# Adaptive layer-norm block: causal rotary attention and expert-choice feed-forward

A Trainium2 kernel in Tile, and a series of changes to it. Each change is traced through the code, then its result is given.

The kernel first computes the modulation vectors into DRAM, then runs causal attention for each batch, then an expert feed-forward that gathers rows of `out`, transforms them and scatters them back. Since `rope_tables(L, 16)` fills tiles of width `DH`, D is 256, and since `project(b)` has the halves `[0]` and `[1]`, NC is 2, so L is 1024, NT is 8 and TC is 4. In attention, `maxima` puts the negated row maximum of the scores into one extra row of `qT`, which meets a row of ones in `kT`, so that `attend` gets shifted scores directly; a ones column in `v` yields the softmax denominator. `weave` interleaves the steps of `attend` with the next group's `maxima` and the next batch's `prepare`, and `project` applies the output matrix and stores the rows. Dependencies between engines are tracked by Tile, and a tile keeps its slot until every access to it has been made.

## The inputs

The reference program's inputs, by name, type and shape:

~~~text
L0_attn_x: float32 [16, 1024, 256]
L0_attn_ln_gamma: float32 [256]
L0_attn_ln_beta: float32 [256]
L0_attn_Wq: float32 [256, 256]
L0_attn_bq: float32 [256]
L0_attn_Wk: float32 [256, 256]
L0_attn_bk: float32 [256]
L0_attn_Wv: float32 [256, 256]
L0_attn_bv: float32 [256]
L0_attn_Wo: float32 [256, 256]
L0_attn_bo: float32 [256]
L0_ffn_combine_weights: float32 [2048, 8]
L0_ffn_top_idx: int32 [512, 8]
L0_ffn_W1: float32 [8, 256, 1024]
L0_ffn_b1: float32 [8, 1024]
L0_ffn_W2: float32 [8, 1024, 256]
L0_ffn_b2: float32 [8, 256]
L0_c: float32 [16, 256]
L0_wmod: float32 [256, 1536]
~~~

## The kernel

This version passes the check below.

~~~python
from contextlib import ExitStack
import numpy as np
import concourse.bass as bass
import concourse.tile as tile
from concourse import mybir
from concourse.bass import ts
from concourse.masks import make_identity
from concourse._compat import with_exitstack
F32 = mybir.dt.float32
BF16 = mybir.dt.bfloat16
I32 = mybir.dt.int32
AF = mybir.ActivationFunctionType
ALU = mybir.AluOpType
AX = mybir.AxisListType
P = 128
EPS = 1e-5
NEG = -1e30
def weave(main, *others):
    main = list(main)
    others = [list(o) for o in others]
    done = [0] * len(others)
    for n, step in enumerate(main):
        step()
        for k, o in enumerate(others):
            while done[k] < len(o) * (n + 1) // len(main):
                o[done[k]]()
                done[k] += 1
@with_exitstack
def adaln_block_kernel(
    ctx: ExitStack,
    tc: tile.TileContext,
    x: bass.AP,
    ln_gamma: bass.AP,
    ln_beta: bass.AP,
    Wq: bass.AP,
    bq: bass.AP,
    Wk: bass.AP,
    bk: bass.AP,
    Wv: bass.AP,
    bv: bass.AP,
    Wo: bass.AP,
    bo: bass.AP,
    combine: bass.AP,
    top_idx: bass.AP,
    W1: bass.AP,
    b1: bass.AP,
    W2: bass.AP,
    b2: bass.AP,
    cT: bass.AP,
    wmod: bass.AP,
    rope_cos: bass.AP,
    rope_sin: bass.AP,
    out: bass.AP,
):
    nc = tc.nc
    B, L, D = x.shape
    H = 16
    DH = D // H
    KC = D // P
    NT = L // P
    GH = 4
    NG = H // GH
    W = 32
    QC = 512
    NC = L // QC
    TC = QC // P
    scale = 1.0 / float(np.sqrt(DH))
    const = ctx.enter_context(tc.tile_pool(name="const", bufs=1))
    dram = ctx.enter_context(tc.tile_pool(name="dram", bufs=1, space=bass.MemoryType.DRAM))
    ident = const.tile([P, P], F32, name="ident")
    make_identity(nc, ident)
    eps = const.tile([P, NT], F32, name="eps")
    nc.vector.memset(eps, EPS)
    mhalf = const.tile([P, NT], F32, name="mhalf")
    nc.vector.memset(mhalf, -0.5)
    mod_a = dram.tile([B, 3 * D], F32, name="mod_a")
    mod_b = dram.tile([B, 3 * D], F32, name="mod_b")
    with tc.tile_pool(name="mod", bufs=1) as mp, tc.tile_pool(
        name="mod_ps", bufs=2, space=bass.MemoryType.PSUM
    ) as mps:
        c_sb = mp.tile([P, KC, B], F32, name="c_sb")
        nc.sync.dma_start(out=c_sb, in_=cT.rearrange("(k p) b -> p k b", p=P))
        wm = mp.tile([P, KC, 6 * D], F32, name="wm")
        nc.sync.dma_start(out=wm, in_=wmod.rearrange("(k p) n -> p k n", p=P))
        sg = mp.tile([P, KC, B], F32, name="sg")
        nc.scalar.activation(sg, c_sb, AF.Sigmoid)
        nc.vector.tensor_mul(sg, sg, c_sb)
        mod = mp.tile([B, 6 * D], F32, name="mod")
        for n in range(6 * D // 512):
            ps = mps.tile([B, 512], F32, name="ps")
            for k in range(KC):
                nc.tensor.matmul(
                    ps, lhsT=sg[:, k, :], rhs=wm[:, k, ts(n, 512)], start=(k == 0), stop=(k == KC - 1)
                )
            nc.scalar.copy(mod[:, ts(n, 512)], ps)
        for half, dst in ((0, mod_a), (1, mod_b)):
            o = half * 3 * D
            m3 = mod[:, o : o + 3 * D]
            sc, g = m3[:, D : 2 * D], m3[:, 2 * D : 3 * D]
            nc.vector.tensor_scalar_add(sc, sc, 1.0)
            sign = mp.tile([B, D], F32, name="sign")
            nc.vector.tensor_scalar(sign, g, 0.0, 2.0, ALU.is_ge, ALU.mult)
            nc.vector.tensor_scalar_add(sign, sign, -1.0)
            mag = mp.tile([B, D], F32, name="mag")
            nc.vector.tensor_mul(mag, g, sign)
            nc.vector.tensor_scalar_max(mag, mag, 0.25)
            nc.vector.tensor_mul(g, mag, sign)
            nc.sync.dma_start(out=dst[:, :], in_=m3)
    with ExitStack() as actx:
        wts = actx.enter_context(tc.tile_pool(name="wts", bufs=1))
        two = actx.enter_context(tc.tile_pool(name="two", bufs=2))
        wk = actx.enter_context(tc.tile_pool(name="wk", bufs=2))
        ps_s = actx.enter_context(tc.tile_pool(name="ps_s", bufs=3, space=bass.MemoryType.PSUM))
        ps_1 = actx.enter_context(tc.tile_pool(name="ps_1", bufs=1, space=bass.MemoryType.PSUM))
        wqk_sb = wts.tile([P, KC, 2 * D], F32, name="wqk_sb")
        wv_sb = wts.tile([P, KC, D], F32, name="wv_sb")
        wo_sb = wts.tile([P, KC, D], F32, name="wo_sb")
        for dst, src in (
            (wqk_sb[:, :, 0:D], Wq),
            (wqk_sb[:, :, D : 2 * D], Wk),
            (wv_sb[:, :, :], Wv),
            (wo_sb[:, :, :], Wo),
        ):
            nc.sync.dma_start(out=dst, in_=src.rearrange("(k p) n -> p k n", p=P))
        bqk_bc = wts.tile([P, 2 * D], F32, name="bqk_bc")
        bv_bc = wts.tile([P, D], F32, name="bv_bc")
        bo_bc = wts.tile([P, D], F32, name="bo_bc")
        for dst, src in (
            (bqk_bc[:, 0:D], bq),
            (bqk_bc[:, D : 2 * D], bk),
            (bv_bc[:, :], bv),
            (bo_bc[:, :], bo),
        ):
            nc.sync.dma_start(out=dst, in_=src.partition_broadcast(P))
        gam = wts.tile([P, KC], F32, name="gam")
        nc.sync.dma_start(out=gam, in_=ln_gamma)
        bet = wts.tile([P, KC], F32, name="bet")
        nc.sync.dma_start(out=bet, in_=ln_beta)
        cos = wts.tile([P, NT, DH], F32, name="cos")
        nc.sync.dma_start(out=cos, in_=rope_cos)
        sin = wts.tile([P, NT, DH], F32, name="sin")
        nc.sync.dma_start(out=sin, in_=rope_sin)
        identb = wts.tile([P, P], BF16, name="identb")
        nc.vector.tensor_copy(identb, ident)
        masks = []
        for sign in (1, -1):
            m = wts.tile([P, P], BF16, name=f"mask{sign}", tag=f"mask{sign}")
            nc.gpsimd.memset(m, 0.0)
            nc.gpsimd.affine_select(
                out=m,
                in_=m,
                compare_op=ALU.is_ge,
                fill=NEG,
                base=0,
                pattern=[[-sign, P]],
                channel_multiplier=sign,
            )
            masks.append(m)
        cmask, cmaskT = masks
        qk_pads, m_pads, v_pads = [], [], []
        for n in range(2):
            t = wts.tile([P, 2 * H, W], F32, name=f"qk_pad{n}", tag=f"qk_pad{n}")
            nc.gpsimd.memset(t, 0.0)
            nc.vector.memset(t[:, H:, DH : DH + 1], 1.0)
            qk_pads.append(t)
        for n in range(2):
            t = wts.tile([P, NT, GH, W], F32, name=f"m_pad{n}", tag=f"m_pad{n}")
            nc.gpsimd.memset(t, 0.0)
            m_pads.append(t)
            t = wts.tile([P, NT, H, W], F32, name=f"v_pad{n}", tag=f"v_pad{n}")
            nc.gpsimd.memset(t, 0.0)
            nc.vector.memset(t[:, :, :, DH : DH + 1], 1.0)
            v_pads.append(t)
        S = [dict() for _ in range(B)]
        def load(b):
            s = S[b]
            s["x"] = two.tile([P, NT, D], F32, name=f"x_{b}", tag="x")
            nc.sync.dma_start(out=s["x"], in_=x[b].rearrange("(t p) d -> p t d", p=P))
            s["mod"] = two.tile([P, 3, D], F32, name=f"mod_{b}", tag="mod")
            nc.sync.dma_start(
                out=s["mod"].rearrange("p a d -> p (a d)"),
                in_=mod_a[b, :].partition_broadcast(P),
            )
        def stats(src, name):
            st = wk.tile([P, TC, 6], F32, name=f"st_{name}", tag=f"st_{name}")
            mv = wk.tile([P, TC, 2], F32, name=f"mv_{name}", tag=f"mv_{name}")
            for i in range(TC):
                nc.vector.bn_stats(st[:, i, :], src[:, i, :])
                nc.vector.bn_aggr(mv[:, i, :], st[:, i, :])
            r = wk.tile([P, TC], F32, name=f"rstd_{name}", tag=f"rstd_{name}")
            nc.gpsimd.tensor_tensor(r, mv[:, :, 1], eps[:, :TC], ALU.add)
            nc.gpsimd.tensor_tensor(r, r, mhalf[:, :TC], ALU.pow)
            return mv, r
        def norm(dst, src, mv, rstd):
            for i in range(TC):
                nc.vector.tensor_scalar(
                    dst[:, i, :], src[:, i, :], mv[:, i, 0:1], rstd[:, i : i + 1], ALU.subtract, ALU.mult
                )
        def step_h(b, half):
            s = S[b]
            h = wk.tile([P, TC, D], F32, name=f"h_{b}_{half}", tag="h")
            s["h", half] = h
            mv, rstd = stats(s["x"][:, ts(half, TC), :], "x")
            norm(h, s["x"][:, ts(half, TC), :], mv, rstd)
            bc = [P, TC, D]
            nc.gpsimd.tensor_tensor(h, h, s["mod"][:, 1:2, :].to_broadcast(bc), ALU.mult)
            nc.gpsimd.tensor_tensor(h, h, s["mod"][:, 0:1, :].to_broadcast(bc), ALU.add)
        def step_xn(b, half):
            s = S[b]
            h = s["h", half]
            xnT = wk.tile([P, KC, QC], F32, name=f"xnT_{b}_{half}", tag="xnT", bufs=1)
            s["xnT"] = xnT
            mv, rstd = stats(h, "h")
            xn = wk.tile([P, TC, D], F32, name=f"xn_{b}_{half}", tag="xn", bufs=1)
            norm(xn, h, mv, rstd)
            for k in range(KC):
                pt = ps_1.tile([P, TC, P], F32, name=f"ptx_{b}_{half}_{k}", tag="misc")
                for i in range(TC):
                    nc.tensor.transpose(pt[:, i, :], xn[:, i, ts(k, P)], ident)
                nc.scalar.activation(
                    xnT[:, k, :],
                    pt.rearrange("p t q -> p (t q)"),
                    AF.Identity,
                    bias=bet[:, k : k + 1],
                    scale=gam[:, k : k + 1],
                )
            xh = s["x"][:, ts(half, TC), :]
            bc = [P, TC, D]
            nc.gpsimd.tensor_tensor(h, h, bo_bc[:, None, :].to_broadcast(bc), ALU.add)
            nc.gpsimd.tensor_tensor(h, h, s["mod"][:, 2:3, :].to_broadcast(bc), ALU.mult)
            nc.gpsimd.tensor_tensor(xh, xh, h, ALU.add)
        def step_qkv(b, t):
            s = S[b]
            if t == 0:
                s["qT"] = two.tile([P, NG, L], F32, name=f"qT_{b}", tag="qT")
                s["kT"] = two.tile([P, NG, L], F32, name=f"kT_{b}", tag="kT")
                s["v"] = v_pads[b % 2]
            xt = s["xnT"]
            pq = ps_1.tile([P, 2 * D], F32, name=f"pq_{b}_{t}", tag="misc")
            for k in range(KC):
                nc.tensor.matmul(
                    pq, lhsT=xt[:, k, ts(t % TC, P)], rhs=wqk_sb[:, k, :], start=(k == 0), stop=(k == KC - 1)
                )
            qk = wk.tile([P, 2 * H, DH], F32, name=f"qk_{b}_{t}", tag="qk")
            nc.vector.tensor_tensor(qk.rearrange("p h d -> p (h d)"), pq, bqk_bc, ALU.add)
            pv = ps_1.tile([P, D], F32, name=f"pv_{b}_{t}", tag="misc")
            for k in range(KC):
                nc.tensor.matmul(
                    pv, lhsT=xt[:, k, ts(t % TC, P)], rhs=wv_sb[:, k, :], start=(k == 0), stop=(k == KC - 1)
                )
            nc.vector.tensor_tensor(
                s["v"][:, t, :, 0:DH],
                pv.rearrange("p (h d) -> p h d", d=DH),
                bv_bc.rearrange("p (h d) -> p h d", d=DH),
                ALU.add,
            )
            tc_ = wk.tile([P, 2 * H, DH], F32, name=f"tc_{b}_{t}", tag="tc")
            nc.vector.tensor_tensor(
                tc_, qk, cos[:, t : t + 1, :].to_broadcast([P, 2 * H, DH]), ALU.mult
            )
            tsn = wk.tile([P, 2 * H, DH], F32, name=f"tsn_{b}_{t}", tag="tsn", bufs=1)
            for e in range(2):
                nc.gpsimd.tensor_tensor(
                    tsn[:, :, e::2],
                    qk[:, :, 1 - e :: 2],
                    sin[:, t : t + 1, e::2].to_broadcast([P, 2 * H, DH // 2]),
                    ALU.mult,
                )
            pad = qk_pads[(b * NT + t) % len(qk_pads)]
            nc.gpsimd.tensor_tensor(pad[:, :, 0:DH], tc_, tsn, ALU.add)
            for n, dst in ((0, s["qT"]), (1, s["kT"])):
                pt = ps_1.tile([P, NG, P], F32, name=f"pt_{b}_{t}_{n}", tag="misc")
                for g in range(NG):
                    h0 = n * H + g * GH
                    nc.tensor.transpose(
                        pt[:, g, :], pad[:, h0 : h0 + GH, :].rearrange("p h c -> p (h c)"), ident
                    )
                nc.scalar.copy(dst[:, :, ts(t, P)], pt)
        def prepare(b):
            steps = [lambda: load(b)]
            steps += [lambda half=half: step_h(b, half) for half in range(NC)]
            for half in range(NC):
                steps.append(lambda half=half: step_xn(b, half))
                steps += [lambda t=t: step_qkv(b, t) for t in range(half * TC, half * TC + TC)]
            return steps
        def maxima(b, G):
            s = S[b]
            mp = m_pads[(b * NG + G) % 2]
            def block(i, pair):
                qT, kT = s["qT"], s["kT"]
                n_c = (i * P) // QC + 1
                dst = mp[:, i, 2 * pair : 2 * pair + 2, DH]
                if n_c > 1:
                    parts = wk.tile([P, n_c, 2], F32, name=f"mx_{b}_{G}_{i}_{pair}", tag="mx", bufs=4)
                for c in range(n_c):
                    w = min(QC, (i + 1) * P - c * QC)
                    diag = c == n_c - 1
                    sc = ps_s.tile([P, 2, QC], F32, name=f"m_{b}_{G}_{i}_{pair}_{c}", tag="s")
                    for hh in range(2):
                        r = W * (2 * pair + hh)
                        nc.tensor.matmul(
                            sc[:, hh, 0:w],
                            lhsT=qT[r : r + W, G, ts(i, P)],
                            rhs=kT[r : r + W, G, c * QC : c * QC + w],
                            start=True,
                            stop=not diag,
                        )
                    if diag:
                        for hh in range(2):
                            nc.tensor.matmul(
                                sc[:, hh, w - P : w], lhsT=identb, rhs=cmask, start=False, stop=True
                            )
                    nc.vector.tensor_reduce(
                        dst if n_c == 1 else parts[:, c, :],
                        sc[:, :, 0:w],
                        AX.X,
                        ALU.max,
                        negate=True,
                    )
                for c in range(1, n_c):
                    nc.vector.tensor_tensor(
                        dst if c == n_c - 1 else parts[:, 0, :], parts[:, 0, :], parts[:, c, :], ALU.min
                    )
            def place(c):
                pt = ps_1.tile([P, TC, P], F32, name=f"pm_{b}_{G}_{c}", tag="misc")
                for k in range(TC):
                    nc.tensor.transpose(
                        pt[:, k, :], mp[:, c * TC + k, :, :].rearrange("p h c -> p (h c)"), ident
                    )
                q = s["qT"][:, G, ts(c, QC)]
                nc.vector.tensor_tensor(q, pt.rearrange("p t q -> p (t q)"), q, ALU.add)
            steps = []
            for c in range(NC):
                for i in range(c * TC, c * TC + TC):
                    steps += [lambda i=i, pair=pair: block(i, pair) for pair in range(2)]
                steps.append(lambda c=c: place(c))
            return steps
        def attend(b, G):
            s = S[b]
            acc = {}
            def block(c, j):
                qT, kT, v = s["qT"], s["kT"], s["v"]
                q0 = max(c * QC, j * P)
                w = (c + 1) * QC - q0
                last = (c + 1) * TC - 1
                diag = j * P >= c * QC
                if j == 0:
                    acc[c] = ps_1.tile([P, QC], F32, name=f"o_{b}_{G}_{c}", tag="acc")
                for pair in range(2):
                    sc = ps_s.tile([P, 2, QC], F32, name=f"s_{b}_{G}_{c}_{j}_{pair}", tag="s")
                    for hh in range(2):
                        r = W * (2 * pair + hh)
                        nc.tensor.matmul(
                            sc[:, hh, 0:w],
                            lhsT=kT[r : r + W, G, ts(j, P)],
                            rhs=qT[r : r + W, G, q0 : q0 + w],
                            start=True,
                            stop=not diag,
                        )
                    if diag:
                        for hh in range(2):
                            nc.tensor.matmul(
                                sc[:, hh, 0:P], lhsT=identb, rhs=cmaskT, start=False, stop=True
                            )
                    p = wk.tile([P, 2, QC], F32, name=f"p_{b}_{G}_{c}_{j}_{pair}", tag="p", bufs=3)
                    nc.scalar.activation(p[:, :, 0:w], sc[:, :, 0:w], AF.Exp, scale=scale)
                    for hh in range(2):
                        g = 2 * pair + hh
                        nc.tensor.matmul(
                            acc[c][W * g : W * (g + 1), QC - w : QC],
                            lhsT=v[:, j, G * GH + g, :],
                            rhs=p[:, hh, 0:w],
                            start=(j == 0),
                            stop=(j == last),
                        )
            def finish(c):
                if G == 0 and c == 0:
                    s["o"] = wk.tile([P, NT, D], F32, name=f"o_{b}", tag="o", bufs=1)
                oT = wk.tile([P, QC], F32, name=f"oT_{b}_{G}_{c}", tag="oT")
                nc.scalar.copy(oT, acc[c])
                pt = ps_1.tile([P, TC, P], F32, name=f"po_{b}_{G}_{c}", tag="misc")
                for k in range(TC):
                    nc.tensor.transpose(pt[:, k, :], oT[:, ts(k, P)], ident)
                p4 = pt.rearrange("p t (g c) -> p t g c", c=W)
                rden = wk.tile([P, TC, GH], F32, name=f"rden_{b}_{G}_{c}", tag="rden")
                nc.vector.reciprocal(rden, p4[:, :, :, DH])
                for k in range(TC):
                    nc.vector.tensor_tensor(
                        s["o"][:, c * TC + k, G * GH * DH : (G + 1) * GH * DH].rearrange(
                            "p (g d) -> p g d", d=DH
                        ),
                        p4[:, k, :, 0:DH],
                        rden[:, k, :, None].to_broadcast([P, GH, DH]),
                        ALU.mult,
                    )
            steps = []
            for c in range(NC):
                steps += [lambda c=c, j=j: block(c, j) for j in range((c + 1) * TC)]
                steps.append(lambda c=c: finish(c))
            return steps
        def project(b):
            s = S[b]
            def half_(c):
                oT = wk.tile([P, KC, QC], F32, name=f"onT_{b}_{c}", tag="onT", bufs=1)
                for k in range(KC):
                    pt = ps_1.tile([P, TC, P], F32, name=f"pn_{b}_{c}_{k}", tag="misc")
                    for i in range(TC):
                        nc.tensor.transpose(pt[:, i, :], s["o"][:, c * TC + i, ts(k, P)], ident)
                    nc.scalar.copy(oT[:, k, :], pt.rearrange("p t q -> p (t q)"))
                for u in range(TC // 2):
                    t0 = c * TC + 2 * u
                    po = ps_1.tile([P, 2, D], F32, name=f"pw_{b}_{t0}", tag="misc")
                    for i in range(2):
                        for k in range(KC):
                            nc.tensor.matmul(
                                po[:, i, :],
                                lhsT=oT[:, k, ts(2 * u + i, P)],
                                rhs=wo_sb[:, k, :],
                                start=(k == 0),
                                stop=(k == KC - 1),
                            )
                    y = wk.tile([P, 2, D], F32, name=f"y_{b}_{t0}", tag="y")
                    nc.vector.tensor_tensor(
                        y, po, s["mod"][:, 2:3, :].to_broadcast([P, 2, D]), ALU.mult
                    )
                    nc.gpsimd.tensor_tensor(y, y, s["x"][:, t0 : t0 + 2, :], ALU.add)
                    nc.sync.dma_start(
                        out=out[b * L + t0 * P : b * L + (t0 + 2) * P, :].rearrange(
                            "(t p) d -> p t d", p=P
                        ),
                        in_=y,
                    )
            return [lambda c=c: half_(c) for c in range(NC)]
        for step in prepare(0) + maxima(0, 0):
            step()
        for b in range(B):
            nxt = prepare(b + 1) if b + 1 < B else []
            third = -(-len(nxt) // (NG - 1))
            for G in range(NG):
                main = attend(b, G)
                if G == 0 and b > 0:
                    main.insert(2, project(b - 1)[1])
                if G + 1 < NG:
                    weave(main, maxima(b, G + 1), nxt[G * third : (G + 1) * third])
                else:
                    main.insert(TC + 4, project(b)[0])
                    weave(main, maxima(b + 1, 0) if b + 1 < B else [])
        project(B - 1)[1]()
    C, E = top_idx.shape
    FF = W1.shape[2]
    NF = FF // P
    NCT = C // P
    N = combine.shape[0]
    shift = L.bit_length() - 1
    assert L == 1 << shift
    idx_pool = ctx.enter_context(tc.tile_pool(name="idx_pool", bufs=1))
    fw = ctx.enter_context(tc.tile_pool(name="fw", bufs=2))
    fk = ctx.enter_context(tc.tile_pool(name="fk", bufs=2))
    fps = ctx.enter_context(tc.tile_pool(name="fps", bufs=2, space=bass.MemoryType.PSUM))
    idx = idx_pool.tile([P, NCT, E], I32, name="idx")
    nc.sync.dma_start(out=idx, in_=top_idx.rearrange("(t p) e -> p t e", p=P))
    bidx = idx_pool.tile([P, NCT, E], I32, name="bidx")
    nc.vector.tensor_single_scalar(bidx, idx, shift, ALU.arith_shift_right)
    widx = idx_pool.tile([P, NCT, E], I32, name="widx")
    nc.vector.tensor_scalar_min(widx, idx, float(N - 1))
    idxf = idx_pool.tile([P, NCT, E], F32, name="idxf")
    nc.vector.tensor_copy(idxf, idx)
    b1_sb = idx_pool.tile([P, E, NF], F32, name="b1_sb")
    nc.sync.dma_start(out=b1_sb, in_=b1)
    def gather(dst, table, index):
        nc.gpsimd.indirect_dma_start(
            out=dst,
            out_offset=None,
            in_=table,
            in_offset=bass.IndirectOffsetOnAxis(ap=index, axis=0),
        )
    xg = idx_pool.tile([P, E, NCT, D], F32, name="xg")
    for e in range(E):
        for t in range(NCT):
            gather(xg[:, e, t, :], out[:, :], idx[:, t, e : e + 1])
    for e in range(E):
        w1_sb = fw.tile([P, KC, FF], F32, name=f"w1_{e}", tag="w1")
        nc.sync.dma_start(out=w1_sb, in_=W1[e].rearrange("(k p) f -> p k f", p=P))
        w2_sb = fw.tile([P, NF, D], F32, name=f"w2_{e}", tag="w2")
        nc.sync.dma_start(out=w2_sb, in_=W2[e].rearrange("(k p) d -> p k d", p=P))
        b2_bc = fw.tile([P, D], F32, name=f"b2_{e}", tag="b2")
        nc.sync.dma_start(out=b2_bc, in_=b2[e].partition_broadcast(P))
        modg = fw.tile([P, NCT, 3 * D], F32, name=f"modg_{e}", tag="modg")
        cw = fw.tile([P, NCT, E], F32, name=f"cw_{e}", tag="cw")
        for t in range(NCT):
            gather(modg[:, t, :], mod_b[:, :], bidx[:, t, e : e + 1])
            gather(cw[:, t, :], combine[:, :], widx[:, t, e : e + 1])
        xe = xg[:, e, :, :]
        mv = fk.tile([P, NCT, 2], F32, name=f"fmv_{e}", tag="fmv")
        for t in range(NCT):
            st = fk.tile([P, 6], F32, name=f"fst_{e}_{t}", tag="fst")
            nc.vector.bn_stats(st, xe[:, t, :])
            nc.vector.bn_aggr(mv[:, t, :], st)
        rstd = fk.tile([P, NCT], F32, name=f"frstd_{e}", tag="frstd")
        nc.gpsimd.tensor_tensor(rstd, mv[:, :, 1], eps[:, :NCT], ALU.add)
        nc.gpsimd.tensor_tensor(rstd, rstd, mhalf[:, :NCT], ALU.pow)
        hn = fk.tile([P, NCT, D], F32, name=f"hn_{e}", tag="hn")
        for t in range(NCT):
            nc.vector.tensor_scalar(
                hn[:, t, :], xe[:, t, :], mv[:, t, 0:1], rstd[:, t : t + 1], ALU.subtract, ALU.mult
            )
        nc.vector.tensor_tensor(hn, hn, modg[:, :, D : 2 * D], ALU.mult)
        nc.vector.tensor_tensor(hn, hn, modg[:, :, 0:D], ALU.add)
        hT = fk.tile([P, KC, C], F32, name=f"hT_{e}", tag="hT")
        for k in range(KC):
            pt = fps.tile([P, NCT, P], F32, name=f"fpt_{e}_{k}", tag="fpt")
            for t in range(NCT):
                nc.tensor.transpose(pt[:, t, :], hn[:, t, ts(k, P)], ident)
            nc.vector.tensor_copy(hT[:, k, :], pt.rearrange("p t q -> p (t q)"))
        gT = fk.tile([P, NF, C], F32, name=f"gT_{e}", tag="gT")
        for f in range(NF):
            ph = fps.tile([P, C], F32, name=f"ph_{e}_{f}", tag="ph")
            for k in range(KC):
                nc.tensor.matmul(
                    ph, lhsT=w1_sb[:, k, ts(f, P)], rhs=hT[:, k, :], start=(k == 0), stop=(k == KC - 1)
                )
            nc.scalar.activation(
                gT[:, f, :], ph, AF.Gelu_apprx_tanh, bias=b1_sb[:, e, f : f + 1]
            )
        for t in range(NCT):
            po = fps.tile([P, D], F32, name=f"fo_{e}_{t}", tag="fo")
            for f in range(NF):
                nc.tensor.matmul(
                    po, lhsT=gT[:, f, ts(t, P)], rhs=w2_sb[:, f, :], start=(f == 0), stop=(f == NF - 1)
                )
            y = fk.tile([P, D], F32, name=f"fy_{e}_{t}", tag="fy")
            nc.vector.tensor_tensor(y, po, b2_bc, ALU.add)
            nc.vector.scalar_tensor_tensor(
                y, y, cw[:, t, e : e + 1], modg[:, t, 2 * D : 3 * D], ALU.mult, ALU.mult
            )
            pi = fps.tile([P, P], F32, name=f"pi_{e}_{t}", tag="fpt")
            nc.tensor.transpose(pi, idxf[:, t, e : e + 1].to_broadcast([P, P]), ident)
            same = fk.tile([P, P], F32, name=f"same_{e}_{t}", tag="same")
            nc.vector.tensor_scalar(same, pi, idxf[:, t, e : e + 1], None, ALU.is_equal)
            psum = fps.tile([P, D], F32, name=f"fs_{e}_{t}", tag="fs")
            nc.tensor.matmul(psum, lhsT=same, rhs=y, start=True, stop=True)
            cur = fk.tile([P, D], F32, name=f"cur_{e}_{t}", tag="cur")
            gather(cur, out[:, :], idx[:, t, e : e + 1])
            nc.vector.tensor_tensor(cur, psum, cur, ALU.add)
            nc.gpsimd.indirect_dma_start(
                out=out[:, :],
                out_offset=bass.IndirectOffsetOnAxis(ap=idx[:, t, e : e + 1], axis=0),
                in_=cur,
                in_offset=None,
            )
def rope_tables(L, d):
    inv = (np.float32(1.0) / np.float32(10000.0) ** (np.arange(0, d, 2, dtype=np.float32) / np.float32(d))).astype(
        np.float32
    )
    a = (np.arange(L, dtype=np.float32)[:, None] * inv[None, :]).astype(np.float64)
    cos = np.repeat(np.cos(a), 2, axis=1)
    sin = np.stack([-np.sin(a), np.sin(a)], axis=-1).reshape(L, d)
    def tiled(t):
        return np.ascontiguousarray(t.astype(np.float32).reshape(L // P, P, d).transpose(1, 0, 2))
    return tiled(cos), tiled(sin)
def laid_out(inputs):
    a = {k: np.asarray(v) for k, v in inputs.items()}
    _, L, D = a["L0_attn_x"].shape
    E, FF = a["L0_ffn_b1"].shape
    cos, sin = rope_tables(L, 16)
    def by_partition(v):
        return v.reshape(*v.shape[:-1], v.shape[-1] // P, P)
    arrays = [
        a["L0_attn_x"],
        by_partition(a["L0_attn_ln_gamma"]).T,
        by_partition(a["L0_attn_ln_beta"]).T,
        *(a[f"L0_attn_{n}"] for n in ("Wq", "bq", "Wk", "bk", "Wv", "bv", "Wo", "bo")),
        a["L0_ffn_combine_weights"],
        a["L0_ffn_top_idx"],
        a["L0_ffn_W1"],
        by_partition(a["L0_ffn_b1"]).transpose(2, 0, 1),
        a["L0_ffn_W2"],
        a["L0_ffn_b2"],
        a["L0_c"].T,
        a["L0_wmod"],
        cos,
        sin,
    ]
    names = (
        "x ln_gamma ln_beta Wq bq Wk bk Wv bv Wo bo combine top_idx W1 b1 W2 b2 cT wmod rope_cos rope_sin"
    ).split()
    return {f"in_{n}_dram": np.ascontiguousarray(v) for n, v in zip(names, arrays, strict=True)}
def build(arrays):
    import concourse.bacc as bacc
    nc = bacc.Bacc("TRN2", target_bir_lowering=False, num_devices=1)
    args = [
        nc.dram_tensor(n, v.shape, mybir.dt.from_np(v.dtype), kind="ExternalInput").ap()
        for n, v in arrays.items()
    ]
    B, L, D = arrays["in_x_dram"].shape
    args.append(nc.dram_tensor("out_0_dram", (B * L, D), F32, kind="ExternalOutput").ap())
    with tile.TileContext(nc) as tc:
        adaln_block_kernel(tc, *args)
    return nc
def kernel(**inputs):
    from concourse.bass_utils import run_bass_kernel_spmd
    arrays = laid_out(inputs)
    r = run_bass_kernel_spmd(build(arrays), [arrays], core_ids=[0])
    return r.results[0]["out_0_dram"].reshape(inputs["L0_attn_x"].shape)
~~~

## The check

Each version is built for the chip and then run in the instruction-level simulator with its race detector on. The run must end, and the outputs must be finite and agree with the reference within bounds. A version can fail by a data race (a PSUM bank conflict among them), a semaphore race, a deadlock, NaN or inf, wrong values, a read of memory that it has not written, or a refusal by the build. The simulator fills memory that was never written with NaN and refuses most reads of bytes that still belong to an earlier tile. Tile gives a tile its slot at its first write; tiles of one tag take their slots in the order in which the code first writes them, while other ready work may be reordered; a deadlock over slots is found when the kernel is built.

## Change 1, to the kernel above

~~~diff
--- before.py
+++ after.py
@@ -433,19 +433,20 @@
             return [lambda c=c: half_(c) for c in range(NC)]
         for step in prepare(0) + maxima(0, 0):
             step()
+        ahead = []
         for b in range(B):
             nxt = prepare(b + 1) if b + 1 < B else []
             third = -(-len(nxt) // (NG - 1))
             for G in range(NG):
-                main = attend(b, G)
-                if G == 0 and b > 0:
-                    main.insert(2, project(b - 1)[1])
                 if G + 1 < NG:
-                    weave(main, maxima(b, G + 1), nxt[G * third : (G + 1) * third])
+                    mx = maxima(b, G + 1)
                 else:
-                    main.insert(TC + 4, project(b)[0])
-                    weave(main, maxima(b + 1, 0) if b + 1 < B else [])
-        project(B - 1)[1]()
+                    mx = maxima(b + 1, 0) if b + 1 < B else []
+                part = nxt[G * third : (G + 1) * third] if G < NG - 1 else []
+                weave(attend(b, G), mx, part, ahead if G == 0 else [])
+            ahead = project(b)
+        for step in ahead:
+            step()
     C, E = top_idx.shape
     FF = W1.shape[2]
     NF = FF // P
~~~

The change drops the two hand-placed `project` insertions and instead weaves both halves of `project(b)` into `attend(b + 1, 0)` through the list `ahead`, running the last batch's halves after the loop. Two things are to be checked: whether `project(b)` reads `s["x"]` and `s["mod"]` before `load(b + 2)` needs their slots, and whether it finishes reading `s["o"]` before the next batch's `finish(0)` needs that slot.

With NC = 2 and TC = 4, `attend(1, 0)` has 14 steps and `prepare(2)` has 13, of which `third` = 5 fall to G = 0. `weave` emits `load(2)`, where there is a third batch, after main step 3 and the two steps of `project(0)` after steps 7 and 14. Those steps read `x_0` and `mod_0`. Batches 0 and 1 fill both slots of each tag, so `load(2)` waits for `project(0)`.

Main step 5 is `finish(0)`. Its `po_1_0_0` takes the only `misc` slot, and the `tensor_tensor` that reads it makes the first write to `o_1`, on a tag with `bufs=1`. `o_0` holds that slot until `project(0)` has transposed it. After step 7 the next `misc` tiles are `pm_1_1_0` of `place(0)`, then `pn_0_0_0` of `half_(0)`.

So `o_1` waits for `o_0`, `o_0` for `pn_0_0_0`, that for `pm_1_1_0`, that for `po_1_0_0`, and `po_1_0_0` for the write into `o_1`. `step_xn(2, 0)`, placed before `half_(1)`, closes a second circle through `x`, but it stands later on `misc`.

Verdict: it deadlocks.

Result: the version deadlocked.

~~~text
DeadlockException: Deadlock detected!
Tile x_2_2608 (needed by I-2609, InstDMACopy from kernel.py::178) is waiting for a slot of tag 'x' of pool 'two' (bufs=2); all of that tag's slots are held by x_0_182, x_1_741.
Tile mod_2_2610 (needed by I-2611, InstDMACopy from kernel.py::180) is waiting for a slot of tag 'mod' of pool 'two' (bufs=2); all of that tag's slots are held by mod_0_184, mod_1_743.
Tile o_1_2642 (needed by I-2652, InstTensorTensor from kernel.py::388) is waiting for a slot of tag 'o' of pool 'wk' (bufs=1); all of that tag's slots are held by o_0_775.
Tile pm_1_1_0_2723 (needed by I-2724, InstMatmult from kernel.py::327) is waiting for a slot of tag 'misc' of pool 'ps_1' (bufs=1); all of that tag's slots are held by po_1_0_0_2645.
[cut]
~~~

## Change 2, to the kernel above

~~~diff
--- before.py
+++ after.py
@@ -300,8 +300,8 @@
                         r = W * (2 * pair + hh)
                         nc.tensor.matmul(
                             sc[:, hh, 0:w],
-                            lhsT=qT[r : r + W, G, ts(i, P)],
-                            rhs=kT[r : r + W, G, c * QC : c * QC + w],
+                            lhsT=qT[r : r + DH, G, ts(i, P)],
+                            rhs=kT[r : r + DH, G, c * QC : c * QC + w],
                             start=True,
                             stop=not diag,
                         )
@@ -343,7 +343,6 @@
                 q0 = max(c * QC, j * P)
                 w = (c + 1) * QC - q0
                 last = (c + 1) * TC - 1
-                diag = j * P >= c * QC
                 if j == 0:
                     acc[c] = ps_1.tile([P, QC], F32, name=f"o_{b}_{G}_{c}", tag="acc")
                 for pair in range(2):
@@ -352,18 +351,23 @@
                         r = W * (2 * pair + hh)
                         nc.tensor.matmul(
                             sc[:, hh, 0:w],
-                            lhsT=kT[r : r + W, G, ts(j, P)],
-                            rhs=qT[r : r + W, G, q0 : q0 + w],
+                            lhsT=kT[r : r + DH + 1, G, ts(j, P)],
+                            rhs=qT[r : r + DH + 1, G, q0 : q0 + w],
                             start=True,
-                            stop=not diag,
+                            stop=True,
                         )
-                    if diag:
-                        for hh in range(2):
-                            nc.tensor.matmul(
-                                sc[:, hh, 0:P], lhsT=identb, rhs=cmaskT, start=False, stop=True
-                            )
                     p = wk.tile([P, 2, QC], F32, name=f"p_{b}_{G}_{c}_{j}_{pair}", tag="p", bufs=3)
                     nc.scalar.activation(p[:, :, 0:w], sc[:, :, 0:w], AF.Exp, scale=scale)
+                    if j * P >= c * QC:
+                        nc.gpsimd.affine_select(
+                            out=p[:, :, 0:P],
+                            in_=p[:, :, 0:P],
+                            compare_op=ALU.is_ge,
+                            fill=0.0,
+                            base=0,
+                            pattern=[[0, 2], [1, P]],
+                            channel_multiplier=-1,
+                        )
                     for hh in range(2):
                         g = 2 * pair + hh
                         nc.tensor.matmul(
~~~

The change trims the score matmuls to `DH` partitions in `maxima` and `DH + 1` in `attend`, and replaces the `cmaskT` matmul with an `affine_select` on `p` after the exponential. Two things are to be checked: whether the partitions left out of `qT` and `kT` contribute nothing the scores need, and whether `affine_select` zeroes exactly the entries of `p[:, :, 0:P]` whose key follows its query.

`qk_pads` hold zeros and a 1.0 at column `DH` of the K heads; `step_qkv` writes only `pad[:, :, 0:DH]`. Transposed, each 32-partition head has data in rows 0–15, row 16 zero in `qT` and one in `kT`, and zeros below. Each `block(i, pair)` of `maxima` precedes the `place(c)` that changes its query columns, so row 16 contributes 0 × 1 and 16 rows give the full score. `place` adds the transpose of a tile that is nonzero only at column `DH` of each head, so `attend` needs rows 0–16 and the other fifteen add zero. The starts `r` stay 0, 32, 64 and 96.

On the diagonal `q0` equals `j * P`, so partition k of `p[:, :, 0:P]` is key `j * P` + k and column n is query `j * P` + n. The pattern gives n − k for both heads; `is_ge` keeps n ≥ k, and 0.0 replaces every later key. `w` is at least 128. The activation, the select and the matmuls all access `p`, so they are ordered, and the ones column of `v` sums the same zeroed entries.

Verdict: it passes the check.

Result: the version passed the check.

## Change 3, on top of change 2

This one passes the check and is taken as given; later changes start from it.

~~~diff
--- before.py
+++ after.py
@@ -142,21 +142,17 @@
         nc.sync.dma_start(out=sin, in_=rope_sin)
         identb = wts.tile([P, P], BF16, name="identb")
         nc.vector.tensor_copy(identb, ident)
-        masks = []
-        for sign in (1, -1):
-            m = wts.tile([P, P], BF16, name=f"mask{sign}", tag=f"mask{sign}")
-            nc.gpsimd.memset(m, 0.0)
-            nc.gpsimd.affine_select(
-                out=m,
-                in_=m,
-                compare_op=ALU.is_ge,
-                fill=NEG,
-                base=0,
-                pattern=[[-sign, P]],
-                channel_multiplier=sign,
-            )
-            masks.append(m)
-        cmask, cmaskT = masks
+        cmask = wts.tile([P, P], BF16, name="cmask")
+        nc.gpsimd.memset(cmask, 0.0)
+        nc.gpsimd.affine_select(
+            out=cmask,
+            in_=cmask,
+            compare_op=ALU.is_ge,
+            fill=NEG,
+            base=0,
+            pattern=[[-1, P]],
+            channel_multiplier=1,
+        )
         qk_pads, m_pads, v_pads = [], [], []
         for n in range(2):
             t = wts.tile([P, 2 * H, W], F32, name=f"qk_pad{n}", tag=f"qk_pad{n}")
~~~

## Change 4, on top of change 3

~~~diff
--- before.py
+++ after.py
@@ -69,7 +69,7 @@
     dram = ctx.enter_context(tc.tile_pool(name="dram", bufs=1, space=bass.MemoryType.DRAM))
     ident = const.tile([P, P], F32, name="ident")
     make_identity(nc, ident)
-    eps = const.tile([P, NT], F32, name="eps")
+    eps = const.tile([P, 2 * NT], F32, name="eps")
     nc.vector.memset(eps, EPS)
     mhalf = const.tile([P, NT], F32, name="mhalf")
     nc.vector.memset(mhalf, -0.5)
@@ -154,7 +154,7 @@
             channel_multiplier=1,
         )
         qk_pads, m_pads, v_pads = [], [], []
-        for n in range(2):
+        for n in range(3):
             t = wts.tile([P, 2 * H, W], F32, name=f"qk_pad{n}", tag=f"qk_pad{n}")
             nc.gpsimd.memset(t, 0.0)
             nc.vector.memset(t[:, H:, DH : DH + 1], 1.0)
~~~

The change doubles the width of `eps` to `2 * NT` columns and builds three `qk_pad` tiles instead of two. Two things are to be checked: whether every tile that `(b * NT + t) % len(qk_pads)` selects holds its zeros and its ones column before the transposes read it, and whether all pools open together with `wts` still fit in a partition of SBUF.

The loop runs `nc.gpsimd.memset(t, 0.0)` and then `nc.vector.memset(t[:, H:, DH : DH + 1], 1.0)` on each of the three tiles before any is appended and used. `step_qkv` writes only `pad[:, :, 0:DH]`, so columns 16–31 keep those values in every rotation. The first place holds.

In bytes per partition, each `qk_pad` is 32 × 32 × 4 = 4,096. `wts` holds weights 8,192, biases 4,096, `gam` and `bet` 64 after padding, `cos` and `sin` 1,024, `identb` and `cmask` 512, `qk_pads` 12,288, `m_pads` 8,192 and `v_pads` 32,768: 67,136. `two` holds 2 × 44,032 = 88,064, and `const` 608.

`wk` needs 12,288 for `p`, 16,384 for `h` and `o`, 12,288 for `xnT`, `xn` and `onT`, 16,384 for `qk`, `tc`, `oT` and `y`, 2,048 for `tsn` and 896 for small tiles: 60,288. The Trainium skill's page "SBUF — State Buffer" leaves 208 KiB, or 212,992. The tiles listed for the other pools take 155,808, leaving at most 57,184, so `wk` exceeds the partition by at least 3,104 bytes.

Verdict: the build refuses it.

Result: the version was refused by the build.

~~~text
ValueError: Not enough space for pool "wk" with 58.875 kb per partition, max_allocated=0 in MemoryType.SB. There was 55.6875 kb per partition left
  Pool allocated at kernel.py:112
  line 603, in kernel: r = run_bass_kernel_spmd(build(arrays), [arrays], core_ids=[0])
  line 598, in build: adaln_block_kernel(tc, *args)
~~~

## Change 5, on top of change 3

~~~diff
--- before.py
+++ after.py
@@ -254,7 +254,7 @@
             nc.vector.tensor_tensor(
                 tc_, qk, cos[:, t : t + 1, :].to_broadcast([P, 2 * H, DH]), ALU.mult
             )
-            tsn = wk.tile([P, 2 * H, DH], F32, name=f"tsn_{b}_{t}", tag="tsn", bufs=1)
+            tsn = wk.tile([P, 2 * H, DH], F32, name=f"tsn_{b}_{t}", tag="tsn")
             for e in range(2):
                 nc.gpsimd.tensor_tensor(
                     tsn[:, :, e::2],
@@ -352,7 +352,7 @@
                             start=True,
                             stop=True,
                         )
-                    p = wk.tile([P, 2, QC], F32, name=f"p_{b}_{G}_{c}_{j}_{pair}", tag="p", bufs=3)
+                    p = wk.tile([P, 2, QC], F32, name=f"p_{b}_{G}_{c}_{j}_{pair}", tag="p", bufs=4)
                     nc.scalar.activation(p[:, :, 0:w], sc[:, :, 0:w], AF.Exp, scale=scale)
                     if j * P >= c * QC:
                         nc.gpsimd.affine_select(
~~~

The change gives the tag `tsn` the pool's default of two buffers instead of one and raises the tag `p` from three buffers to four. Two things are to be checked: whether the pools open alongside `wk` still fit in a partition of SBUF, and whether each `p` slot is reused only after the matmuls into `acc[c]` have read its earlier tile.

One `tsn` tile is 32 × 16 × 4 = 2,048 bytes per partition and one `p` tile 2 × 512 × 4 = 4,096. The tags now take 4,096 and 16,384. The rest of `wk` is 16,384 for `h` and `o`, 12,288 for `xnT`, `xn` and `onT`, 16,384 for `qk`, `tc`, `oT` and `y`, and 896 for small tiles, so the pool needs 66,432.

Open beside it are `const` with 576, `wts` with 63,040 (32,768 of it `v_pads`) and `two` with 88,064 (two buffers each of `x`, `mod`, `qT` and `kT`): 151,680. The Trainium skill's page "SBUF — State Buffer" gives 224 − 16 = 208 KiB, or 212,992, so at most 61,312 remain and `wk` is at least 5,120 too large. Either increase alone already exceeds it: `wk` would need 62,336 with only the second `tsn`, or 64,384 with only the fourth `p`.

A `p` slot is released after all accesses to its tile, among them the two matmuls into `acc[c]`, so the rotation over four slots is ordered. The pool that would hold those slots cannot be placed.

Verdict: the build refuses it.

Result: the version was refused by the build.

~~~text
ValueError: Not enough space for pool "wk" with 64.875 kb per partition, max_allocated=0 in MemoryType.SB. There was 59.71875 kb per partition left
  Pool allocated at kernel.py:112
  line 603, in kernel: r = run_bass_kernel_spmd(build(arrays), [arrays], core_ids=[0])
  line 598, in build: adaln_block_kernel(tc, *args)
~~~

## Change 6, on top of change 3

~~~diff
--- before.py
+++ after.py
@@ -433,19 +433,20 @@
             return [lambda c=c: half_(c) for c in range(NC)]
         for step in prepare(0) + maxima(0, 0):
             step()
+        ahead = []
         for b in range(B):
             nxt = prepare(b + 1) if b + 1 < B else []
             third = -(-len(nxt) // (NG - 1))
             for G in range(NG):
-                main = attend(b, G)
-                if G == 0 and b > 0:
-                    main.insert(2, project(b - 1)[1])
                 if G + 1 < NG:
-                    weave(main, maxima(b, G + 1), nxt[G * third : (G + 1) * third])
+                    mx = maxima(b, G + 1)
                 else:
-                    main.insert(TC + 4, project(b)[0])
-                    weave(main, maxima(b + 1, 0) if b + 1 < B else [])
-        project(B - 1)[1]()
+                    mx = maxima(b + 1, 0) if b + 1 < B else []
+                part = nxt[G * third : (G + 1) * third] if G < NG - 1 else []
+                weave(attend(b, G), mx, part, ahead if G == 0 else [])
+            ahead = project(b)
+        for step in ahead:
+            step()
     C, E = top_idx.shape
     FF = W1.shape[2]
     NF = FF // P
~~~

The change collects both halves of `project(b)` in `ahead` and weaves them into the next batch's `attend` at `G == 0`, in place of the two `main.insert` calls, with the final batch's halves run afterwards. Two things are to be checked: whether the single `o` buffer is free when the next batch's `finish(0)` first writes it, and whether `load(b + 2)` finds the `x` and `mod` slots released.

`project(0)` becomes `ahead` and is woven at b = 1, G = 0 into `attend(1, 0)`: four blocks, `finish(0)`, eight blocks, `finish(1)`, 14 steps in all. For its two entries `len(o) * (n + 1) // len(main)` reaches 1 at n = 6 and 2 at n = 13. `finish(0)` runs at n = 4, where `po_1_0_0` takes the single `misc` slot and the `tensor_tensor` that reads it first writes `o_1`.

`o_0` still owns the one `o` slot, because `half_(0)` and `half_(1)` have yet to transpose it. The transposes of `half_(0)` write `pn_0_0_0`, also tagged `misc`. In code order that follows `pm_1_1_0` of `place(0)`, which follows `po_1_0_0`. The circle is `o_1`, `o_0`, `pn_0_0_0`, `pm_1_1_0`, `po_1_0_0` and back to `o_1`.

Where there is a third batch, `load(2)` is emitted at n = 2, with batches 0 and 1 in both slots of `x` and of `mod`. Batch 0's are read by the halves caught in that circle, so neither slot is released. `step_xn(2, 0)` at n = 11 would close another circle before `half_(1)`, but its `misc` tile lies behind the blocked one.

Verdict: it deadlocks.

Result: the version deadlocked.

~~~text
DeadlockException: Deadlock detected!
Tile x_2_2533 (needed by I-2534, InstDMACopy from kernel.py::174) is waiting for a slot of tag 'x' of pool 'two' (bufs=2); all of that tag's slots are held by x_0_177, x_1_730.
Tile mod_2_2535 (needed by I-2536, InstDMACopy from kernel.py::176) is waiting for a slot of tag 'mod' of pool 'two' (bufs=2); all of that tag's slots are held by mod_0_179, mod_1_732.
Tile o_1_2565 (needed by I-2575, InstTensorTensor from kernel.py::388) is waiting for a slot of tag 'o' of pool 'wk' (bufs=1); all of that tag's slots are held by o_0_762.
Tile pm_1_1_0_2646 (needed by I-2647, InstMatmult from kernel.py::323) is waiting for a slot of tag 'misc' of pool 'ps_1' (bufs=1); all of that tag's slots are held by po_1_0_0_2568.
[cut]
~~~
